# A change to a kernel

A Trainium2 kernel in Tile for eight cores. Each change is traced through the code before it is run; then its result is given, and at the end why.

## The inputs

From the reference program:

~~~python
kernel_name = 'mk_sandwich_d1_jaxref_r8_531cce'
~~~

The reference program's inputs, by name, type and shape, before any split over the cores:

~~~text
L0_attn_x: bfloat16 [4, 1024, 128]
L0_attn_wq: bfloat16 [128, 32]
L0_attn_bq: bfloat16 [32]
L0_attn_wqc: bfloat16 [32, 0]
L0_attn_bqc: bfloat16 [0]
L0_attn_wqr: bfloat16 [128, 128]
L0_attn_bqr: bfloat16 [128]
L0_attn_wkv: bfloat16 [128, 32]
L0_attn_bkv: bfloat16 [32]
L0_attn_wkr: bfloat16 [128, 128]
L0_attn_bkr: bfloat16 [128]
L0_attn_wkc: bfloat16 [32, 0]
L0_attn_bkc: bfloat16 [0]
L0_attn_wv: bfloat16 [32, 128]
L0_attn_bv: bfloat16 [128]
L0_attn_wo: bfloat16 [128, 128]
L0_attn_bo: bfloat16 [128]
L0_ffn_ln_scale: bfloat16 [128]
L0_ffn_ln_bias: bfloat16 [128]
L0_ffn_gate_w: bfloat16 [8, 128]
L0_ffn_Wg: bfloat16 [8, 128, 256]
L0_ffn_Wu: bfloat16 [8, 128, 256]
L0_ffn_Wd: bfloat16 [8, 256, 128]
L0_ffn_sWg: bfloat16 [128, 256]
L0_ffn_sWu: bfloat16 [128, 256]
L0_ffn_sWd: bfloat16 [256, 128]
~~~

## The kernel

This version passes the check below.

~~~python
import math
import numpy as np
import ml_dtypes
import concourse.bass as bass
import concourse.tile as tile
from concourse import mybir
F32 = mybir.dt.float32
BF16 = mybir.dt.bfloat16
ACT = mybir.ActivationFunctionType
ALU = mybir.AluOpType
NE = 8
SCALE = 1.0 / math.sqrt(8.0)
def input_shard_spec():
    return {"L0_attn_x": (("core_a", "core_b"), None, None)}
def _tables():
    inv = 1.0 / 10000.0 ** (np.arange(0, 128, 2, dtype=np.float32) / 128)
    ang = np.arange(1024, dtype=np.float32)[:, None] * inv[None, :]
    emb = np.concatenate([ang, ang], axis=-1)
    cos = np.cos(emb).T.astype(np.float32)
    sin = np.sin(emb).T.astype(np.float32)
    sin[:64] *= -1.0
    cs = np.stack([cos, sin], axis=1)
    own = cs.reshape(128, 2, 4, 2, 2, 64)
    csk = cs.reshape(128, 2, 4, 256)
    csm = np.stack([np.concatenate([csk, own[:, :, :, :, h, :].reshape(128, 2, 4, 128)], axis=3).transpose(0, 2, 1, 3)
                    for h in range(2)])
    i = np.arange(128)[:, None] % 64
    k = np.arange(128)[None, :]
    ml = np.stack([np.where((k - 64 * h >= 1) & (np.minimum(k - 64 * h - 1, 63) == i), -30000.0, 0.0) for h in range(2)])
    mr = (i >= np.arange(64)[None, :]).astype(np.float32)
    dm = np.concatenate([ml, np.stack([mr, mr])], axis=2)
    bf = ml_dtypes.bfloat16
    return csm.astype(bf), dm.astype(bf)
def kernel(tc, ins, outs):
    nc = tc.nc
    out = outs[0]
    g = {k: ins["L0_" + k] for k in (
        "attn_x", "attn_wqr", "attn_bqr", "attn_wkv", "attn_bkv", "attn_wkr", "attn_bkr",
        "attn_wv", "attn_bv", "attn_wo", "attn_bo", "ffn_ln_scale", "ffn_ln_bias",
        "ffn_gate_w", "ffn_Wg", "ffn_Wu", "ffn_Wd", "ffn_sWg", "ffn_sWu", "ffn_sWd")}
    x = g["attn_x"]
    csm_np, dm_np = _tables()
    csm_d = nc.inline_tensor(csm_np, name="csm_tab")
    dm_d = nc.inline_tensor(dm_np, name="dm_tab")
    idb_d = nc.inline_tensor(np.eye(128).astype(ml_dtypes.bfloat16), name="idb_tab")
    idf_d = nc.inline_tensor(np.eye(128).astype(np.float32), name="idf_tab")
    pm = np.zeros((128, 8), np.float32)
    for p in range(128):
        pm[p, (p // 8) % 8] = 1.0
    pm_d = nc.inline_tensor(np.repeat(pm[:, :, None], 128, axis=2).astype(ml_dtypes.bfloat16), name="pm_tab")
    half = nc.sync.partition_id() % 2
    half_pe = nc.tensor.partition_id() % 2
    from contextlib import ExitStack
    with ExitStack() as es:
        cst = es.enter_context(tc.sbuf_pool(name="cst", bufs=1))
        wrk = es.enter_context(tc.sbuf_pool(name="wrk", bufs=2))
        hpool = es.enter_context(tc.sbuf_pool(name="hp", bufs=4))
        ppool = es.enter_context(tc.sbuf_pool(name="pp", bufs=8))
        big = es.enter_context(tc.psum_pool(name="big", bufs=2))
        accp = es.enter_context(tc.psum_pool(name="accp", bufs=1))
        gup = es.enter_context(tc.psum_pool(name="gup", bufs=2))
        sml = es.enter_context(tc.psum_pool(name="sml", bufs=1))
        def T(shape, dt, name):
            return cst.tile(shape, dt, name=name)
        xk = T([128, 8, 128], BF16, "xk")
        xr = x[0].rearrange("(j p) e -> p j e", p=128)
        idb = T([128, 128], BF16, "idb")
        wk = T([128, 192], BF16, "wk")
        wq = T([128, 192], BF16, "wq")
        csm = T([128, 4, 2, 384], BF16, "csm")
        brow = T([128, 4, 192], BF16, "brow")
        oneb = T([128, 256], BF16, "oneb")
        rowb = T([10, 128], BF16, "rowb")
        wkv = T([128, 128], BF16, "wkv")
        wv = T([128, 128], BF16, "wv")
        xo = T([128, 4, 128], BF16, "xo")
        dm = T([128, 192], BF16, "dm")
        pmk = T([128, 8, 128], BF16, "pmk")
        idf = T([128, 128], F32, "idf")
        wob = T([128, 128], BF16, "wob")
        bo1 = T([1, 128], BF16, "bo1")
        vz = T([128, 8, 4, 160], BF16, "vz")
        epsc = T([128, 1], F32, "epsc")
        dum = T([128, 1], F32, "dum")
        nc.vector.memset(epsc[:], 1e-5)
        nc.vector.memset(oneb[:], 1.0)
        nc.gpsimd.memset(brow[:].bitcast(F32), 0.0)
        nc.gpsimd.memset(wkv[:], 0.0)
        nc.gpsimd.memset(wv[:], 0.0)
        dps = gup.tile([128, 512], F32, name="dps", tag="gu")
        for n in range(15):
            nc.tensor.matmul(dps[:, 0:256], lhsT=oneb[:, 0:128], rhs=oneb[:], start=True, stop=True)
        for j in range(8):
            nc.vector.memset(vz[:, j].bitcast(F32), 0.0)
        nc.sync.dma_start(out=xk[:, 0:2, :], in_=xr[:, 0:2, :])
        nc.scalar.activation(dum[:], epsc[:], ACT.Sqrt)
        nc.sync.dma_start(out=xk[:, 2:4, :], in_=xr[:, 2:4, :])
        nc.sync.dma_start(out=wk[:, 0:128], in_=g["attn_wkr"][:, :])
        nc.gpsimd.dma_start(out=brow[0:1, 0, 0:128], in_=g["attn_bkr"][:].unsqueeze(0))
        nc.gpsimd.dma_start(out=brow[0:1, 1, 0:128], in_=g["attn_bqr"][:].unsqueeze(0))
        nc.sync.dma_start(out=wq[:, 0:128], in_=g["attn_wqr"][:, :])
        nc.scalar.dma_start(out=xk[:, 4:8, :], in_=xr[:, 4:8, :])
        nc.scalar.dma_start(out=idb[:], in_=idb_d[:, :])
        nc.gpsimd.dma_start(out=brow[0:1, 2, 0:32], in_=g["attn_bkv"][:].unsqueeze(0))
        nc.gpsimd.dma_start(out=brow[0:1, 3, 0:128], in_=g["attn_bv"][:].unsqueeze(0))
        nc.sync.dma_start(out=csm[:, 0], in_=csm_d[bass.ds(half, 1), :, 0].squeeze(0))
        nc.scalar.dma_start(out=wkv[:, 0:32], in_=g["attn_wkv"][:, :])
        nc.sync.dma_start(out=csm[:, 1], in_=csm_d[bass.ds(half, 1), :, 1].squeeze(0))
        nc.sync.dma_start(out=wv[0:32, :], in_=g["attn_wv"][:, :])
        nc.sync.dma_start(out=pmk[:], in_=pm_d[:, :, :])
        nc.sync.dma_start(out=csm[:, 2:4], in_=csm_d[bass.ds(half, 1), :, 2:4].squeeze(0))
        nc.sync.dma_start(out=dm[:], in_=dm_d[bass.ds(half, 1), :, :].squeeze(0))
        nc.sync.dma_start(out=wob[:], in_=g["attn_wo"][:, :])
        nc.sync.dma_start(out=bo1[:], in_=g["attn_bo"][:].unsqueeze(0))
        nc.sync.dma_start(out=rowb[0:8, :], in_=g["ffn_gate_w"][:, :])
        nc.sync.dma_start(out=rowb[8:9, :], in_=g["ffn_ln_scale"][:].unsqueeze(0))
        nc.sync.dma_start(out=rowb[9:10, :], in_=g["ffn_ln_bias"][:].unsqueeze(0))
        xov = x[0].rearrange("(c a h r) e -> h a r c e", a=2, h=2, r=64)
        for a in range(2):
            nc.sync.dma_start(out=xo[64 * a:64 * a + 64, :, :], in_=xov[bass.ds(half, 1), a].squeeze(0))
        nc.sync.dma_start(out=idf[:], in_=idf_d[:, :])
        WG = T([128, 9, 256], BF16, "WG")
        WU = T([128, 9, 256], BF16, "WU")
        WD = T([128, 9, 2, 128], BF16, "WD")
        nc.sync.dma_start(out=WG[:, 8, :], in_=g["ffn_sWg"][:, :])
        nc.sync.dma_start(out=WU[:, 8, :], in_=g["ffn_sWu"][:, :])
        nc.sync.dma_start(out=WD[:, 8], in_=g["ffn_sWd"][:, :].rearrange("(i p) d -> p i d", p=128))
        nc.sync.dma_start(out=WG[:, 0:8, :], in_=g["ffn_Wg"].rearrange("n e i -> e n i"))
        nc.sync.dma_start(out=WU[:, 0:8, :], in_=g["ffn_Wu"].rearrange("n e i -> e n i"))
        for i in range(2):
            nc.sync.dma_start(out=WD[:, 0:8, i, :], in_=g["ffn_Wd"][:, 128 * i:128 * i + 128, :].rearrange("n p d -> p n d"))
        st = T([128, 8, 6], F32, "st")
        mv = T([128, 8, 2], F32, "mv")
        rs = T([128, 8], F32, "rs")
        sd = T([128, 8], F32, "sd")
        xn = T([128, 8, 128], BF16, "xn")
        xnT = T([128, 8, 128], BF16, "xnT")
        xnv = xnT[:].rearrange("p j (h r) -> p j h r", h=2)
        kq = T([128, 4, 384], BF16, "kq")
        qz = T([128, 8, 512], BF16, "qz")
        ckv = T([128, 1024], BF16, "ckv")
        gelus = []
        def st_stats(s):
            for j in (2 * s, 2 * s + 1):
                nc.vector.bn_stats(st[:, j, :], xk[:, j, :])
            for j in (2 * s, 2 * s + 1):
                nc.vector.bn_aggr(mv[:, j, :], st[:, j, :])
            sl = slice(2 * s, 2 * s + 2)
            nc.scalar.activation(sd[:, sl], mv[:, sl, 1], ACT.Sqrt, bias=epsc[:])
        def st_norm(s):
            sl = slice(2 * s, 2 * s + 2)
            nc.vector.reciprocal(rs[:, sl], sd[:, sl])
            tp = accp.tile([128, 2, 128], BF16, name="tp", tag="acc")
            for i in range(2):
                j = 2 * s + i
                nc.vector.tensor_scalar(xn[:, j, :], xk[:, j, :], mv[:, j, 0:1], rs[:, j:j + 1], ALU.subtract, ALU.mult)
                nc.tensor.transpose(tp[:, i, :], xn[:, j, :], idb[:])
            nc.scalar.copy(xnT[:, sl, :], tp[:])
        def st_mm(s):
            bb = gup.tile([128, 512], F32, name="bb", tag="gu")
            ab = big.tile([128, 2, 512], F32, name="ab", tag="big")
            cv = sml.tile([128, 256], F32, name="cv", tag="sml")
            for (dst, i) in ((bb, 1), (ab, 0)):
                for (w_, n, c0, wd, rhs) in ((wk, 0, 0, 256, xnT[:, 2 * s:2 * s + 2, :]),
                                             (wq, 1, 256, 128, xnv[:, 2 * s:2 * s + 2, bass.ds(half_pe, 1), :])):
                    o = dst[:, c0:c0 + wd] if i else dst[:, 0, c0:c0 + wd]
                    nc.tensor.matmul(o, lhsT=w_[:, 64 * i:64 * i + 128], rhs=rhs, start=True, stop=False)
                    nc.tensor.matmul(o, lhsT=brow[:, n, 64 * i:64 * i + 128], rhs=oneb[:, 0:wd], start=False, stop=True)
            bt = wrk.tile([128, 384], BF16, name="bt")
            t1 = wrk.tile([128, 384], BF16, name="t1")
            t2 = wrk.tile([128, 384], BF16, name="t2")
            nc.scalar.copy(bt[:], bb[:, 0:384])
            nc.gpsimd.tensor_tensor(t2[:], bt[:], csm[:, s, 1, :], ALU.mult)
            nc.vector.tensor_tensor(t1[:], ab[:, 0, 0:384], csm[:, s, 0, :], ALU.mult)
            nc.vector.tensor_add(t1[:], t1[:], t2[:])
            gelus.append(nc.scalar.activation(kq[:, s, :], t1[:], ACT.Gelu))
            nc.vector.tensor_tensor(qz[:, :, 128 * s:128 * s + 128], kq[:, s, 256:384].unsqueeze(1).to_broadcast([128, 8, 128]), pmk[:], ALU.mult)
            nc.tensor.matmul(cv[:], lhsT=wkv[:], rhs=xnT[:, 2 * s:2 * s + 2, :], start=True, stop=False)
            nc.tensor.matmul(cv[:], lhsT=brow[:, 2, 0:128], rhs=oneb[:], start=False, stop=True)
            gelus.append(nc.scalar.activation(ckv[:, 256 * s:256 * s + 256], cv[:], ACT.Gelu))
        def st_v(s):
            vv = accp.tile([128, 2, 128], F32, name="vv", tag="acc")
            for i in range(2):
                j = 2 * s + i
                nc.tensor.matmul(vv[:, i, :], lhsT=ckv[:, 128 * j:128 * j + 128], rhs=wv[:], start=True, stop=True)
            for i in range(2):
                j = 2 * s + i
                nc.scalar.copy(vz[:, j].rearrange("p r (m w) -> p r m w", w=40)[:, :, :, 0:8],
                               vv[:, i, :].rearrange("p (r m d) -> p r m d", r=4, m=4))
        nc.gpsimd.tensor_copy(wk[:, 128:192], wk[:, 0:64])
        nc.gpsimd.tensor_copy(brow[0:1, 0:2, 128:192], brow[0:1, 0:2, 0:64])
        nc.gpsimd.tensor_copy(wq[:, 128:192], wq[:, 0:64])
        st_stats(0)
        st_stats(1)
        st_norm(0)
        st_stats(2)
        st_mm(0)
        st_norm(1)
        st_stats(3)
        st_mm(1)
        st_norm(2)
        st_v(0)
        st_mm(2)
        st_norm(3)
        st_v(1)
        st_mm(3)
        st_v(2)
        st_v(3)
        em = T([128, 4, 32], BF16, "em")
        ones = T([128, 128], F32, "ones")
        mhalf = T([128, 8], F32, "mhalf")
        ebase = T([128, 8], F32, "ebase")
        mr8 = T([128, 4, 8], F32, "mr8")
        nc.gpsimd.memset(em[:], 0.0)
        for m in range(4):
            nc.gpsimd.memset(em[:, m, 8 * m:8 * m + 8], 1.0)
        nc.gpsimd.memset(ones[:], 1.0)
        nc.gpsimd.memset(mhalf[:], -0.5)
        nc.gpsimd.memset(ebase[:], math.e)
        nc.gpsimd.memset(mr8[:], 3.0e38)
        wst = T([128, 6], F32, "wst")
        wmv = T([128, 2], F32, "wmv")
        wo32 = T([128, 128], F32, "wo32")
        bo32 = T([1, 128], F32, "bo32")
        colb = T([128, 10], F32, "colb")
        gws = T([128, 8], F32, "gws")
        gwl = T([128, 8], F32, "gwl")
        gcb = T([128, 8], F32, "gcb")
        bst = T([1, 6], F32, "bst")
        bmv = T([1, 2], F32, "bmv")
        bvc = T([128, 1], F32, "bvc")
        def consts():
            nc.vector.bn_stats(wst[:], wob[:])
            nc.vector.bn_aggr(wmv[:], wst[:])
            nc.vector.tensor_scalar(wo32[:], wob[:], wmv[:, 0:1], None, ALU.subtract)
            nc.vector.bn_stats(bst[:], bo1[:])
            nc.vector.bn_aggr(bmv[:], bst[:])
            nc.vector.tensor_scalar(bo32[:], bo1[:], bmv[:, 0:1], None, ALU.subtract)
            cb_ps = sml.tile([128, 10], BF16, name="cb_ps", tag="sml")
            nc.tensor.transpose(cb_ps[:], rowb[:], idb[0:10, 0:10])
            nc.vector.tensor_copy(colb[:], cb_ps[:])
            bc_ps = sml.tile([128, 1], F32, name="bc_ps", tag="sml")
            nc.tensor.matmul(bc_ps[:], lhsT=brow[:, 3, 0:128], rhs=oneb[:, 0:1], start=True, stop=True)
            nc.vector.tensor_copy(bvc[:], bc_ps[:])
            bw_ps = sml.tile([1, 128], F32, name="bw_ps", tag="sml")
            nc.tensor.matmul(bw_ps[:], lhsT=bvc[:], rhs=wo32[:], start=True, stop=True)
            nc.vector.tensor_add(bo32[:], bo32[:], bw_ps[:])
            nc.vector.tensor_scalar(gws[:], colb[:, 0:8], colb[:, 8:9], None, ALU.mult)
            nc.vector.tensor_scalar(gwl[:], colb[:, 0:8], colb[:, 9:10], None, ALU.mult)
            gc_ps = sml.tile([128, 8], F32, name="gc_ps", tag="sml")
            nc.tensor.matmul(gc_ps[:], lhsT=ones[:], rhs=gwl[:], start=True, stop=True)
            nc.vector.tensor_copy(gcb[:], gc_ps[:])
        yb = [T([128, 128], BF16, f"yb{c}") for c in range(4)]
        ev = [T([128, 8, 128], BF16, f"ev{c}") for c in range(4)]
        cc = es.enter_context(tc.collective(replica_groups=[list(range(8))], shared_outs=[e_[:] for e_ in ev], sems=4))
        ov = out.rearrange("b (c a h r) e -> c a h r b e", a=2, h=2, r=64)
        def share(c):
            inc = cc.remote_dma_broadcast_einops(ev[c][:], yb[c][:], remote_sem=cc.sems[c], repeat="R p f -> S p R f")
            cc.wait_inc(cc.sems[c], inc, acquire=[ev[c][:]])
            for a in range(2):
                for h in range(2):
                    eng = nc.scalar if c == 3 and a == 1 else nc.sync
                    eng.dma_start(out=ov[c, a, h], in_=ev[c][64 * a:64 * a + 64].rearrange("r (b h) e -> r h b e", h=2)[:, h])
        def groups_of(c):
            per_m = [[(m, j, 2 * c if j <= 2 * c else 2 * c + 1, 128 if j <= 2 * c else 64) for j in range(2 * c + 2)] for m in range(4)]
            if c == 0:
                gs = [per_m[0] + per_m[1], per_m[2] + per_m[3]]
            elif c == 1:
                gs = per_m
            elif c == 2:
                gs = []
                for h in range(2):
                    gs += [per_m[2 * h][0:4], per_m[2 * h + 1][0:4], per_m[2 * h][4:6] + per_m[2 * h + 1][4:6]]
            else:
                gs = []
                for m in range(4):
                    gs += [per_m[m][0:4], per_m[m][4:8]]
            res = []
            for gr in gs:
                o, lst = 0, []
                for (m, j, q0, w) in gr:
                    lst.append((m, j, q0, w, o))
                    o += w
                res.append((lst, o))
            return res
        def emit_scores(c, lst, W):
            Ps = []
            for rp in range(2):
                S = big.tile([128, 2, 512], F32, name="S", tag="big")
                P = ppool.tile([128, 2, 512], BF16, name="P")
                for (m, j, q0, w, off) in lst:
                    for i in range(2):
                        pe(nc.tensor.matmul(S[:, i, off:off + w],
                                            lhsT=kq[64 * i:64 * i + 64, j // 2, 128 * (j % 2):128 * (j % 2) + 128],
                                            rhs=qz[64 * i:64 * i + 64, 4 * rp + m, 64 * q0:64 * q0 + w], start=True, stop=(j < 2 * c),
                                            skip_group_check=True))
                    if j >= 2 * c:
                        for i in range(2):
                            pe(nc.tensor.matmul(S[:, i, off:off + 64], lhsT=dm[64 * i:64 * i + 64, 0:128], rhs=dm[64 * i:64 * i + 64, 128:192],
                                                start=False, stop=True, skip_group_check=True))
                ei = nc.scalar.activation(P[:, :, 0:W], S[:, :, 0:W], ACT.Exp, scale=SCALE)
                if c == 0:
                    for gi_ in gelus:
                        tc.add_manual_dep(ei.ins, gi_.ins.name, mybir.DependencyInfo(mybir.DependencyClass.NoSync, mybir.DependencyReason.DATA),
                                          reason="table order")
                Ps.append(P)
                yield Ps
        accs, started = {}, {}
        last_pe = [None]
        NOSYNC = mybir.DependencyInfo(mybir.DependencyClass.NoSync, mybir.DependencyReason.DATA)
        def pe(inst):
            if not state["exps_done"]:
                if last_pe[0] is not None:
                    tc.add_manual_dep(inst.ins, last_pe[0].ins.name, NOSYNC, reason="PE order")
                last_pe[0] = inst
            return inst
        def emit_av(c, lst, Ps, last):
            if c not in accs:
                accs[c] = accp.tile([128, 2, 128], F32, name="acc", tag="acc")
                started[c] = [False] * 4
            acc = accs[c]
            for idx, (m, j, q0, w, off) in enumerate(lst):
                c0 = 64 * (q0 - 2 * c)
                for t in range(2):
                    for r in range(4):
                        lw = vz[:, j, r, 32 * m:32 * m + 32] if t == 0 else em[:, m, :]
                        pe(nc.tensor.matmul(acc[32 * r:32 * r + 32, t, c0:128], lhsT=lw, rhs=Ps[r % 2][:, r // 2, off:off + w],
                                            start=not started[c][r], stop=(last and idx == len(lst) - 1 and t == 1),
                                            skip_group_check=True))
                        started[c][r] = True
        def ln_stats(src, name):
            s6 = wrk.tile([128, 6], F32, name=name + "s6")
            m2 = wrk.tile([128, 2], F32, name=name + "m2")
            v = wrk.tile([128, 1], F32, name=name + "v")
            r_ = wrk.tile([128, 1], F32, name=name + "r")
            nc.vector.bn_stats(s6[:], src)
            nc.vector.bn_aggr(m2[:], s6[:])
            nc.vector.tensor_scalar(v[:], m2[:, 1:2], 1e-5, None, ALU.add)
            nc.gpsimd.tensor_tensor(r_[:], v[:], mhalf[:, 0:1], ALU.pow)
            return m2, r_
        state = {"exps_done": False}
        fs = {}
        def warm(n):
            d = gup.tile([128, 512], F32, name="dps", tag="gu")
            for _ in range(n):
                nc.tensor.matmul(d[:, 0:512], lhsT=qz[:, 0, 0:128], rhs=qz[:, 1, :], start=True, stop=True)
        def chain(c):
            f = fs[c] = {}
            rden = wrk.tile([128, 128], F32, name="rden")
            oT = wrk.tile([128, 128], F32, name="oT")
            if c < 3:
                oa = wrk.tile([128, 2, 128], F32, name="oa")
                nc.vector.tensor_copy(oa[:], accs[c][:])
                yield
            else:
                oa = accs[c]
            nc.vector.reciprocal(rden[:, 0:64], oa[:, 1, 0:64])
            yield
            nc.vector.reciprocal(rden[:, 64:128], oa[:, 1, 64:128])
            nc.vector.tensor_mul(oT[:], oa[:, 0, :], rden[:])
            yield
            a_ps = sml.tile([128, 128], F32, name="a_ps", tag="sml")
            nc.tensor.matmul(a_ps[:], lhsT=oT[:], rhs=wo32[:], start=True, stop=False)
            nc.tensor.matmul(a_ps[:], lhsT=ones[0:1, :], rhs=bo32[:], start=False, stop=True)
            a_sb = wrk.tile([128, 128], F32, name="a_sb")
            nc.scalar.copy(a_sb[:], a_ps[:])
            yield
            m2, r_ = ln_stats(a_sb[:], "a")
            yield
            x1 = f["x1"] = wrk.tile([128, 128], F32, name="x1")
            nc.vector.scalar_tensor_tensor(x1[:], in0=a_sb[:], scalar=r_[:], in1=xo[:, c, :], op0=ALU.mult, op1=ALU.add)
            m1, r1 = ln_stats(x1[:], "b")
            yield
            xf = wrk.tile([128, 128], F32, name="xf")
            nc.vector.tensor_scalar(xf[:], x1[:], m1[:, 0:1], r1[:], ALU.subtract, ALU.mult)
            rv = wrk.tile([128, 1], F32, name="rv")
            r2 = wrk.tile([128, 1], F32, name="r2")
            nc.gpsimd.tensor_tensor(rv[:], r1[:], r1[:], ALU.mult)
            nc.gpsimd.tensor_tensor(rv[:], rv[:], m1[:, 1:2], ALU.mult)
            nc.gpsimd.tensor_scalar(rv[:], rv[:], 1.0, 1e-5, ALU.mult, ALU.add)
            nc.gpsimd.tensor_tensor(r2[:], rv[:], mhalf[:, 0:1], ALU.pow)
            yield
            xfp = sml.tile([128, 128], F32, name="xfp", tag="sml")
            nc.tensor.transpose(xfp[:], xf[:], idf[:])
            xfT = wrk.tile([128, 128], F32, name="xfT")
            xfb = f["xfb"] = wrk.tile([128, 128], BF16, name="xfb")
            nc.vector.tensor_copy(xfT[:], xfp[:])
            if c < 3:
                nc.gpsimd.tensor_copy(xfb[:], xfT[:])
            else:
                nc.scalar.copy(xfb[:], xfp[:])
            yield
            lg = wrk.tile([128, 8], F32, name="lg")
            t8 = wrk.tile([128, 8], F32, name="t8")
            ex = wrk.tile([128, 8], F32, name="ex")
            lg_ps = sml.tile([128, 8], F32, name="lg_ps", tag="sml")
            nc.tensor.matmul(lg_ps[:], lhsT=xfT[:], rhs=gws[:], start=True, stop=True)
            nc.vector.scalar_tensor_tensor(lg[:], in0=lg_ps[:], scalar=r2[:], in1=gcb[:], op0=ALU.mult, op1=ALU.add)
            nc.vector.max(t8[:], lg[:])
            z = wrk.tile([128, 1], F32, name="z")
            if state["exps_done"]:
                nc.vector.tensor_scalar(ex[:], lg[:], t8[:, 0:1], None, ALU.subtract)
                nc.gpsimd.tensor_tensor(ex[:], ebase[:], ex[:], ALU.pow)
                nc.vector.reduce_sum(z[:], ex[:], axis=mybir.AxisListType.X)
            else:
                nmx = wrk.tile([128, 1], F32, name="nmx")
                nc.vector.tensor_scalar(nmx[:], t8[:, 0:1], -1.0, None, ALU.mult)
                nc.scalar.activation(ex[:], lg[:], ACT.Exp, bias=nmx[:], accum_out=z[:])
            nsel = wrk.tile([128, 8], F32, name="nsel")
            w = f["w"] = wrk.tile([128, 8], F32, name="w")
            s2 = wrk.tile([128, 1], F32, name="s2")
            nc.vector.tensor_copy(mr8[:, c, 0:2], t8[:, 0:2])
            nc.vector.match_replace(out=nsel[:], in_to_replace=mr8[:, c, :], in_values=lg[:], imm_value=3.0e38)
            yield
            nc.vector.scalar_tensor_tensor(w[:], in0=nsel[:], scalar=3.0e38, in1=ex[:], op0=ALU.is_equal, op1=ALU.mult)
            nc.vector.reduce_sum(s2[:], w[:], axis=mybir.AxisListType.X)
            nc.vector.scalar_tensor_tensor(s2[:], in0=z[:], scalar=1e-5, in1=s2[:], op0=ALU.mult, op1=ALU.add)
            nc.vector.reciprocal(s2[:], s2[:])
            nc.vector.tensor_scalar(w[:], w[:], s2[:], None, ALU.mult)
            yield
        def experts(c):
            f = fs[c]
            fo = wrk.tile([128, 128], F32, name="fo")
            hs = []
            def down():
                y = (gup if state["exps_done"] else sml).tile([128, 2, 128], F32, name="y", tag="gu" if state["exps_done"] else "sml")
                for n, (e, h1) in enumerate(hs):
                    for i in range(2):
                        pe(nc.tensor.matmul(y[:, n, :], lhsT=h1[:, 128 * i:128 * i + 128], rhs=WD[:, e, i, :], start=(i == 0), stop=(i == 1)))
                for n, (e, h1) in enumerate(hs):
                    if e == 8:
                        nc.vector.tensor_copy(fo[:], y[:, n, :])
                    else:
                        nc.vector.scalar_tensor_tensor(fo[:], in0=y[:, n, :], scalar=f["w"][:, e:e + 1], in1=fo[:], op0=ALU.mult, op1=ALU.add)
                hs.clear()
            todo = [8, 0, 1, 2, 3, 4, 5, 6, 7]
            while todo and not state["exps_done"]:
                e = todo.pop(0)
                if len(hs) == 2:
                    e_, h_ = hs.pop(0)
                    y = sml.tile([128, 128], F32, name="y1", tag="sml")
                    for i in range(2):
                        pe(nc.tensor.matmul(y[:], lhsT=h_[:, 128 * i:128 * i + 128], rhs=WD[:, e_, i, :], start=(i == 0), stop=(i == 1)))
                    if e_ == 8:
                        nc.vector.tensor_copy(fo[:], y[:])
                    else:
                        nc.vector.scalar_tensor_tensor(fo[:], in0=y[:], scalar=f["w"][:, e_:e_ + 1], in1=fo[:], op0=ALU.mult, op1=ALU.add)
                gu = gup.tile([128, 512], F32, name="gu", tag="gu")
                for k_, W_ in ((0, WG), (1, WU)):
                    for i in range(2):
                        pe(nc.tensor.matmul(gu[:, 256 * k_ + 128 * i:256 * k_ + 128 * i + 128], lhsT=W_[:, e, 128 * i:128 * i + 128], rhs=f["xfb"][:],
                                            start=True, stop=True))
                th = hpool.tile([128, 256], BF16, name="th")
                h1 = hpool.tile([128, 256], BF16, name="h1")
                nc.scalar.activation(th[:], gu[:, 0:256], ACT.Tanh, scale=0.5)
                nc.vector.scalar_tensor_tensor(h1[:], in0=th[:], scalar=1.0, in1=gu[:, 0:256], op0=ALU.add, op1=ALU.mult)
                nc.vector.scalar_tensor_tensor(h1[:], in0=h1[:], scalar=0.5, in1=gu[:, 256:512], op0=ALU.mult, op1=ALU.mult)
                hs.append((e, h1))
                yield
            pairs = [todo[i:i + 2] for i in range(0, len(todo), 2)]
            nxt = []
            for pair in pairs:
                gu = big.tile([128, 2, 512], F32, name="gu2", tag="big")
                n2 = len(pair)
                for n, e in enumerate(pair):
                    for k_, W_ in ((0, WG), (1, WU)):
                        for i in range(2):
                            nc.tensor.matmul(gu[:, n, 256 * k_ + 128 * i:256 * k_ + 128 * i + 128], lhsT=W_[:, e, 128 * i:128 * i + 128], rhs=f["xfb"][:],
                                             start=True, stop=True)
                if hs:
                    down()
                hs.extend(nxt)
                th = hpool.tile([128, 2, 256], BF16, name="th2")
                h1 = hpool.tile([128, 2, 256], BF16, name="h2")
                nc.scalar.activation(th[:, 0:n2], gu[:, 0:n2, 0:256], ACT.Silu)
                nc.vector.tensor_mul(h1[:, 0:n2], th[:, 0:n2], gu[:, 0:n2, 256:512])
                nxt = [(e, h1[:, n]) for n, e in enumerate(pair)]
                yield
            if hs:
                down()
            if nxt:
                hs.extend(nxt)
                down()
            m3, r3 = ln_stats(fo[:], "c")
            nc.vector.tensor_scalar(fo[:], fo[:], m3[:, 0:1], r3[:], ALU.subtract, ALU.mult)
            nc.vector.tensor_add(yb[c][:], fo[:], f["x1"][:])
            share(c)
            yield
        def step(q):
            while q:
                try:
                    next(q[0])
                    return True
                except StopIteration:
                    q.pop(0)
            return False
        def ffn_ready(c):
            yield from chain(c)
            eq.append(experts(c))
        cq, eq = [], []
        sets = [(c, lst, W, gi == len(groups_of(c)) - 1) for c in range(4) for gi, (lst, W) in enumerate(groups_of(c))]
        consts()
        avq = []
        def flush_av(u):
            if avq and (u is None or avq[0][0] <= u):
                _, c, lst, Ps, last = avq.pop(0)
                emit_av(c, lst, Ps, last)
                if last:
                    cq.append(ffn_ready(c))
        u = 0
        for (c, lst, W, lastg) in sets:
            for rp, Ps in enumerate(emit_scores(c, lst, W)):
                flush_av(u)
                step(cq)
                step(eq)
                u += 1
            h = (len(lst) + 1) // 2
            avq.append((u + 1, c, lst[:h], Ps, False))
            avq.append((u + 2, c, lst[h:], Ps, lastg))
        while avq:
            flush_av(None)
        state["exps_done"] = True
        while cq:
            step(cq)
        while eq:
            step(eq)
~~~

## The check

Each version is built for the chip and then run in the instruction-level simulator with its race detector on. The run must end, and the outputs must be finite and agree with the reference within bounds. A version can fail by a data race, a semaphore race, a deadlock, NaN or inf, wrong values, a read of memory that it has not written, or a refusal by the build. The simulator fills memory that was never written with NaN and refuses most reads of bytes that still belong to an earlier tile. Tile gives a tile its slot at its first write; tiles of one tag take their slots in the order in which the code first writes them, while other ready work may be reordered; a deadlock over slots is found when the kernel is built.

## Change 1, to the kernel above

~~~diff
--- before.py
+++ after.py
@@ -227,6 +227,7 @@
         gwl = T([128, 8], F32, "gwl")
         gcb = T([128, 8], F32, "gcb")
         bst = T([1, 6], F32, "bst")
+        bob = T([128, 128], F32, "bob")
         bmv = T([1, 2], F32, "bmv")
         bvc = T([128, 1], F32, "bvc")
         def consts():
@@ -245,6 +246,9 @@
             bw_ps = sml.tile([1, 128], F32, name="bw_ps", tag="sml")
             nc.tensor.matmul(bw_ps[:], lhsT=bvc[:], rhs=wo32[:], start=True, stop=True)
             nc.vector.tensor_add(bo32[:], bo32[:], bw_ps[:])
+            bb_ps = sml.tile([128, 128], F32, name="bb_ps", tag="sml")
+            nc.tensor.matmul(bb_ps[:], lhsT=ones[0:1, :], rhs=bo32[:], start=True, stop=True)
+            nc.vector.tensor_copy(bob[:], bb_ps[:])
             nc.vector.tensor_scalar(gws[:], colb[:, 0:8], colb[:, 8:9], None, ALU.mult)
             nc.vector.tensor_scalar(gwl[:], colb[:, 0:8], colb[:, 9:10], None, ALU.mult)
             gc_ps = sml.tile([128, 8], F32, name="gc_ps", tag="sml")
@@ -306,13 +310,7 @@
                 Ps.append(P)
                 yield Ps
         accs, started = {}, {}
-        last_pe = [None]
-        NOSYNC = mybir.DependencyInfo(mybir.DependencyClass.NoSync, mybir.DependencyReason.DATA)
         def pe(inst):
-            if not state["exps_done"]:
-                if last_pe[0] is not None:
-                    tc.add_manual_dep(inst.ins, last_pe[0].ins.name, NOSYNC, reason="PE order")
-                last_pe[0] = inst
             return inst
         def emit_av(c, lst, Ps, last):
             if c not in accs:
@@ -338,189 +336,279 @@
             nc.vector.tensor_scalar(v[:], m2[:, 1:2], 1e-5, None, ALU.add)
             nc.gpsimd.tensor_tensor(r_[:], v[:], mhalf[:, 0:1], ALU.pow)
             return m2, r_
-        state = {"exps_done": False}
         fs = {}
-        def warm(n):
-            d = gup.tile([128, 512], F32, name="dps", tag="gu")
-            for _ in range(n):
-                nc.tensor.matmul(d[:, 0:512], lhsT=qz[:, 0, 0:128], rhs=qz[:, 1, :], start=True, stop=True)
-        def chain(c):
-            f = fs[c] = {}
-            rden = wrk.tile([128, 128], F32, name="rden")
-            oT = wrk.tile([128, 128], F32, name="oT")
-            if c < 3:
-                oa = wrk.tile([128, 2, 128], F32, name="oa")
-                nc.vector.tensor_copy(oa[:], accs[c][:])
-                yield
-            else:
-                oa = accs[c]
-            nc.vector.reciprocal(rden[:, 0:64], oa[:, 1, 0:64])
-            yield
-            nc.vector.reciprocal(rden[:, 64:128], oa[:, 1, 64:128])
-            nc.vector.tensor_mul(oT[:], oa[:, 0, :], rden[:])
-            yield
-            a_ps = sml.tile([128, 128], F32, name="a_ps", tag="sml")
-            nc.tensor.matmul(a_ps[:], lhsT=oT[:], rhs=wo32[:], start=True, stop=False)
-            nc.tensor.matmul(a_ps[:], lhsT=ones[0:1, :], rhs=bo32[:], start=False, stop=True)
-            a_sb = wrk.tile([128, 128], F32, name="a_sb")
-            nc.scalar.copy(a_sb[:], a_ps[:])
-            yield
-            m2, r_ = ln_stats(a_sb[:], "a")
+        work = []
+        finals = []
+        def front(c, src, f):
+            m2, r_ = ln_stats(src, "a")
             yield
             x1 = f["x1"] = wrk.tile([128, 128], F32, name="x1")
-            nc.vector.scalar_tensor_tensor(x1[:], in0=a_sb[:], scalar=r_[:], in1=xo[:, c, :], op0=ALU.mult, op1=ALU.add)
+            nc.vector.scalar_tensor_tensor(x1[:], in0=src, scalar=r_[:], in1=xo[:, c, :], op0=ALU.mult, op1=ALU.add)
             m1, r1 = ln_stats(x1[:], "b")
             yield
-            xf = wrk.tile([128, 128], F32, name="xf")
+            xf = f["xf"] = wrk.tile([128, 128], F32, name="xf")
             nc.vector.tensor_scalar(xf[:], x1[:], m1[:, 0:1], r1[:], ALU.subtract, ALU.mult)
             rv = wrk.tile([128, 1], F32, name="rv")
-            r2 = wrk.tile([128, 1], F32, name="r2")
+            r2 = f["r2"] = wrk.tile([128, 1], F32, name="r2")
             nc.gpsimd.tensor_tensor(rv[:], r1[:], r1[:], ALU.mult)
             nc.gpsimd.tensor_tensor(rv[:], rv[:], m1[:, 1:2], ALU.mult)
             nc.gpsimd.tensor_scalar(rv[:], rv[:], 1.0, 1e-5, ALU.mult, ALU.add)
             nc.gpsimd.tensor_tensor(r2[:], rv[:], mhalf[:, 0:1], ALU.pow)
             yield
-            xfp = sml.tile([128, 128], F32, name="xfp", tag="sml")
-            nc.tensor.transpose(xfp[:], xf[:], idf[:])
-            xfT = wrk.tile([128, 128], F32, name="xfT")
-            xfb = f["xfb"] = wrk.tile([128, 128], BF16, name="xfb")
-            nc.vector.tensor_copy(xfT[:], xfp[:])
-            if c < 3:
-                nc.gpsimd.tensor_copy(xfb[:], xfT[:])
-            else:
-                nc.scalar.copy(xfb[:], xfp[:])
-            yield
-            lg = wrk.tile([128, 8], F32, name="lg")
-            t8 = wrk.tile([128, 8], F32, name="t8")
-            ex = wrk.tile([128, 8], F32, name="ex")
-            lg_ps = sml.tile([128, 8], F32, name="lg_ps", tag="sml")
-            nc.tensor.matmul(lg_ps[:], lhsT=xfT[:], rhs=gws[:], start=True, stop=True)
-            nc.vector.scalar_tensor_tensor(lg[:], in0=lg_ps[:], scalar=r2[:], in1=gcb[:], op0=ALU.mult, op1=ALU.add)
+        def project(oT):
+            a_ps = sml.tile([128, 128], F32, name="a_ps", tag="sml")
+            nc.tensor.matmul(a_ps[:], lhsT=oT[:], rhs=wo32[:], start=True, stop=True)
+            a_sb = wrk.tile([128, 128], F32, name="a_sb")
+            nc.vector.tensor_add(a_sb[:], a_ps[:], bob[:])
+            return a_sb
+        def logits(c, f):
+            lg = f["lg"] = wrk.tile([128, 8], F32, name="lg")
+            t8 = f["t8"] = wrk.tile([128, 8], F32, name="t8")
+            lg_ps = f["lg_ps"]
+            nc.vector.scalar_tensor_tensor(lg[:], in0=lg_ps[:], scalar=f["r2"][:], in1=gcb[:], op0=ALU.mult, op1=ALU.add)
             nc.vector.max(t8[:], lg[:])
-            z = wrk.tile([128, 1], F32, name="z")
-            if state["exps_done"]:
-                nc.vector.tensor_scalar(ex[:], lg[:], t8[:, 0:1], None, ALU.subtract)
-                nc.gpsimd.tensor_tensor(ex[:], ebase[:], ex[:], ALU.pow)
-                nc.vector.reduce_sum(z[:], ex[:], axis=mybir.AxisListType.X)
-            else:
-                nmx = wrk.tile([128, 1], F32, name="nmx")
-                nc.vector.tensor_scalar(nmx[:], t8[:, 0:1], -1.0, None, ALU.mult)
-                nc.scalar.activation(ex[:], lg[:], ACT.Exp, bias=nmx[:], accum_out=z[:])
-            nsel = wrk.tile([128, 8], F32, name="nsel")
+        def select(c, f):
+            nsel = f["nsel"] = wrk.tile([128, 8], F32, name="nsel")
+            nc.vector.tensor_copy(mr8[:, c, 0:2], f["t8"][:, 0:2])
+            nc.vector.match_replace(out=nsel[:], in_to_replace=mr8[:, c, :], in_values=f["lg"][:], imm_value=3.0e38)
+        def weights(f, ex, z):
             w = f["w"] = wrk.tile([128, 8], F32, name="w")
             s2 = wrk.tile([128, 1], F32, name="s2")
-            nc.vector.tensor_copy(mr8[:, c, 0:2], t8[:, 0:2])
-            nc.vector.match_replace(out=nsel[:], in_to_replace=mr8[:, c, :], in_values=lg[:], imm_value=3.0e38)
-            yield
-            nc.vector.scalar_tensor_tensor(w[:], in0=nsel[:], scalar=3.0e38, in1=ex[:], op0=ALU.is_equal, op1=ALU.mult)
+            nc.vector.scalar_tensor_tensor(w[:], in0=f["nsel"][:], scalar=3.0e38, in1=ex[:], op0=ALU.is_equal, op1=ALU.mult)
             nc.vector.reduce_sum(s2[:], w[:], axis=mybir.AxisListType.X)
             nc.vector.scalar_tensor_tensor(s2[:], in0=z[:], scalar=1e-5, in1=s2[:], op0=ALU.mult, op1=ALU.add)
             nc.vector.reciprocal(s2[:], s2[:])
             nc.vector.tensor_scalar(w[:], w[:], s2[:], None, ALU.mult)
-            yield
-        def experts(c):
+        def chain(c, oa):
+            f = fs[c] = {}
+            rden = wrk.tile([128, 128], F32, name="rden")
+            oT = wrk.tile([128, 128], F32, name="oT")
+            nc.vector.reciprocal(rden[:, 0:64], oa[:, 1, 0:64])
+            yield
+            yield
+            nc.vector.reciprocal(rden[:, 64:128], oa[:, 1, 64:128])
+            nc.vector.tensor_mul(oT[:], oa[:, 0, :], rden[:])
+            yield
+            yield
+            yield
+            a_sb = project(oT)
+            fr = front(c, a_sb[:], f)
+            next(fr)
+            yield
+            yield
+            next(fr)
+            yield
+            yield
+            next(fr)
+            yield
+            yield
+            xfp = sml.tile([128, 128], F32, name="xfp", tag="sml")
+            nc.tensor.transpose(xfp[:], f["xf"][:], idf[:])
+            xfT = wrk.tile([128, 128], F32, name="xfT")
+            xfb = f["xfb"] = wrk.tile([128, 128], BF16, name="xfb")
+            nc.vector.tensor_copy(xfT[:], xfp[:])
+            nc.gpsimd.tensor_copy(xfb[:], xfT[:])
+            yield
+            work.extend((c, e) for e in (8, 0, 1, 2, 3, 4, 5, 6, 7))
+            f["fo"] = [wrk.tile([128, 128], F32, name=f"fo{n}") for n in range(2)]
+            f["used"] = [False, False]
+            yield
+            lg_ps = f["lg_ps"] = sml.tile([128, 8], F32, name="lg_ps", tag="sml")
+            nc.tensor.matmul(lg_ps[:], lhsT=xfT[:], rhs=gws[:], start=True, stop=True)
+            logits(c, f)
+            nmx = wrk.tile([128, 1], F32, name="nmx")
+            nc.vector.tensor_scalar(nmx[:], f["t8"][:, 0:1], -1.0, None, ALU.mult)
+            select(c, f)
+            yield
+            ex = wrk.tile([128, 8], F32, name="ex")
+            z = wrk.tile([128, 1], F32, name="z")
+            nc.scalar.activation(ex[:], f["lg"][:], ACT.Exp, bias=nmx[:], accum_out=z[:])
+            yield
+            yield
+            yield
+            weights(f, ex, z)
+            yield
+        def add_y(f, n, e, y):
+            fo, used = f["fo"][n], f["used"]
+            if e == 8:
+                nc.vector.tensor_copy(fo[:], y)
+            elif not used[n]:
+                nc.vector.tensor_scalar(fo[:], y, f["w"][:, e:e + 1], None, ALU.mult)
+            else:
+                nc.vector.scalar_tensor_tensor(fo[:], in0=y, scalar=f["w"][:, e:e + 1], in1=fo[:], op0=ALU.mult, op1=ALU.add)
+            used[n] = True
+        def down(y, h_, e_):
+            for i in range(2):
+                nc.tensor.matmul(y, lhsT=h_[:, 128 * i:128 * i + 128], rhs=WD[:, e_, i, :], start=(i == 0), stop=(i == 1))
+        def gate_up(o, c, e):
+            for k_, W_ in ((0, WG), (1, WU)):
+                for i in range(2):
+                    nc.tensor.matmul(o[:, 256 * k_ + 128 * i:256 * k_ + 128 * i + 128], lhsT=W_[:, e, 128 * i:128 * i + 128], rhs=fs[c]["xfb"][:],
+                                     start=True, stop=True)
+        def final(c):
             f = fs[c]
-            fo = wrk.tile([128, 128], F32, name="fo")
-            hs = []
-            def down():
-                y = (gup if state["exps_done"] else sml).tile([128, 2, 128], F32, name="y", tag="gu" if state["exps_done"] else "sml")
-                for n, (e, h1) in enumerate(hs):
-                    for i in range(2):
-                        pe(nc.tensor.matmul(y[:, n, :], lhsT=h1[:, 128 * i:128 * i + 128], rhs=WD[:, e, i, :], start=(i == 0), stop=(i == 1)))
-                for n, (e, h1) in enumerate(hs):
-                    if e == 8:
-                        nc.vector.tensor_copy(fo[:], y[:, n, :])
-                    else:
-                        nc.vector.scalar_tensor_tensor(fo[:], in0=y[:, n, :], scalar=f["w"][:, e:e + 1], in1=fo[:], op0=ALU.mult, op1=ALU.add)
-                hs.clear()
-            todo = [8, 0, 1, 2, 3, 4, 5, 6, 7]
-            while todo and not state["exps_done"]:
-                e = todo.pop(0)
-                if len(hs) == 2:
-                    e_, h_ = hs.pop(0)
-                    y = sml.tile([128, 128], F32, name="y1", tag="sml")
-                    for i in range(2):
-                        pe(nc.tensor.matmul(y[:], lhsT=h_[:, 128 * i:128 * i + 128], rhs=WD[:, e_, i, :], start=(i == 0), stop=(i == 1)))
-                    if e_ == 8:
-                        nc.vector.tensor_copy(fo[:], y[:])
-                    else:
-                        nc.vector.scalar_tensor_tensor(fo[:], in0=y[:], scalar=f["w"][:, e_:e_ + 1], in1=fo[:], op0=ALU.mult, op1=ALU.add)
-                gu = gup.tile([128, 512], F32, name="gu", tag="gu")
-                for k_, W_ in ((0, WG), (1, WU)):
-                    for i in range(2):
-                        pe(nc.tensor.matmul(gu[:, 256 * k_ + 128 * i:256 * k_ + 128 * i + 128], lhsT=W_[:, e, 128 * i:128 * i + 128], rhs=f["xfb"][:],
-                                            start=True, stop=True))
-                th = hpool.tile([128, 256], BF16, name="th")
-                h1 = hpool.tile([128, 256], BF16, name="h1")
-                nc.scalar.activation(th[:], gu[:, 0:256], ACT.Tanh, scale=0.5)
-                nc.vector.scalar_tensor_tensor(h1[:], in0=th[:], scalar=1.0, in1=gu[:, 0:256], op0=ALU.add, op1=ALU.mult)
-                nc.vector.scalar_tensor_tensor(h1[:], in0=h1[:], scalar=0.5, in1=gu[:, 256:512], op0=ALU.mult, op1=ALU.mult)
-                hs.append((e, h1))
-                yield
-            pairs = [todo[i:i + 2] for i in range(0, len(todo), 2)]
-            nxt = []
-            for pair in pairs:
-                gu = big.tile([128, 2, 512], F32, name="gu2", tag="big")
-                n2 = len(pair)
-                for n, e in enumerate(pair):
-                    for k_, W_ in ((0, WG), (1, WU)):
-                        for i in range(2):
-                            nc.tensor.matmul(gu[:, n, 256 * k_ + 128 * i:256 * k_ + 128 * i + 128], lhsT=W_[:, e, 128 * i:128 * i + 128], rhs=f["xfb"][:],
-                                             start=True, stop=True)
-                if hs:
-                    down()
-                hs.extend(nxt)
-                th = hpool.tile([128, 2, 256], BF16, name="th2")
-                h1 = hpool.tile([128, 2, 256], BF16, name="h2")
-                nc.scalar.activation(th[:, 0:n2], gu[:, 0:n2, 0:256], ACT.Silu)
-                nc.vector.tensor_mul(h1[:, 0:n2], th[:, 0:n2], gu[:, 0:n2, 256:512])
-                nxt = [(e, h1[:, n]) for n, e in enumerate(pair)]
-                yield
-            if hs:
-                down()
-            if nxt:
-                hs.extend(nxt)
-                down()
+            fo = f["fo"][0]
+            if f["used"][1]:
+                nc.vector.tensor_add(fo[:], fo[:], f["fo"][1][:])
             m3, r3 = ln_stats(fo[:], "c")
+            yield
             nc.vector.tensor_scalar(fo[:], fo[:], m3[:, 0:1], r3[:], ALU.subtract, ALU.mult)
             nc.vector.tensor_add(yb[c][:], fo[:], f["x1"][:])
             share(c)
             yield
+        tq, hq = [], []
+        def unit_experts():
+            new, y = None, None
+            if work:
+                c, e = work.pop(0)
+                gu = gup.tile([128, 512], F32, name="gu", tag="gu")
+                gate_up(gu, c, e)
+                th = hpool.tile([128, 256], BF16, name="th")
+                nc.scalar.activation(th[:], gu[:, 0:256], ACT.Tanh, scale=0.5)
+                new = (c, e, gu, th)
+            if hq:
+                c2, e2, h2 = hq.pop(0)
+                y = sml.tile([128, 128], F32, name="y1", tag="sml")
+                down(y[:], h2, e2)
+            if tq:
+                product()
+            if y is not None:
+                add_y(fs[c2], 0, e2, y[:])
+                if e2 == 7:
+                    finals.append(final(c2))
+            if new:
+                tq.append(new)
+        def product():
+            c1, e1, gu1, th1 = tq.pop(0)
+            h1 = hpool.tile([128, 256], BF16, name="h1")
+            nc.vector.scalar_tensor_tensor(h1[:], in0=th1[:], scalar=1.0, in1=gu1[:, 0:256], op0=ALU.add, op1=ALU.mult)
+            nc.vector.scalar_tensor_tensor(h1[:], in0=h1[:], scalar=0.5, in1=gu1[:, 256:512], op0=ALU.mult, op1=ALU.mult)
+            hq.append((c1, e1, h1))
         def step(q):
             while q:
                 try:
-                    next(q[0])
-                    return True
+                    return next(q[0]) or 0
                 except StopIteration:
                     q.pop(0)
-            return False
-        def ffn_ready(c):
-            yield from chain(c)
-            eq.append(experts(c))
-        cq, eq = [], []
+            return 0
         sets = [(c, lst, W, gi == len(groups_of(c)) - 1) for c in range(4) for gi, (lst, W) in enumerate(groups_of(c))]
         consts()
         avq = []
+        cq = []
         def flush_av(u):
             if avq and (u is None or avq[0][0] <= u):
                 _, c, lst, Ps, last = avq.pop(0)
                 emit_av(c, lst, Ps, last)
-                if last:
-                    cq.append(ffn_ready(c))
-        u = 0
-        for (c, lst, W, lastg) in sets:
-            for rp, Ps in enumerate(emit_scores(c, lst, W)):
-                flush_av(u)
+                if last and c < 3:
+                    oa = wrk.tile([128, 2, 128], F32, name="oa")
+                    nc.vector.tensor_copy(oa[:], accs[c][:])
+                    cq.append(chain(c, oa))
+        EN = mybir.EngineType
+        with tc.manual_schedule(engines={EN.DVE, EN.PE, EN.Activation, EN.Pool}):
+            u = 0
+            for (c, lst, W, lastg) in sets:
+                for rp, Ps in enumerate(emit_scores(c, lst, W)):
+                    flush_av(u)
+                    step(cq)
+                    step(cq)
+                    unit_experts()
+                    step(finals)
+                    u += 1
+                h = (len(lst) + 1) // 2
+                avq.append((u + 1, c, lst[:h], Ps, False))
+                avq.append((u + 2, c, lst[h:], Ps, lastg))
+            while avq:
+                flush_av(None)
+            while cq:
                 step(cq)
+            def tail_experts(c, items):
+                f = fs[c]
+                pairs = [items[i:i + 2] for i in range(0, len(items), 2)]
+                ys = []
+                def load(pair):
+                    gu = big.tile([128, 2, 512], F32, name="gu2", tag="big")
+                    for n, e in enumerate(pair):
+                        gate_up(gu[:, n], c, e)
+                    th = hpool.tile([128, 2, 256], BF16, name="th2")
+                    nc.scalar.activation(th[:, 0:len(pair)], gu[:, 0:len(pair), 0:256], ACT.Silu)
+                    return pair, gu, th
+                def sums():
+                    for n, e, y in ys.pop(0):
+                        add_y(f, n, e, y)
+                nxt = load(pairs.pop(0)) if pairs else None
+                mine = [h for h in hq if h[0] == c]
+                if mine:
+                    y = gup.tile([128, 2, 128], F32, name="y", tag="gu")
+                    for n, (_, e_, h_) in enumerate(mine):
+                        down(y[:, n, :], h_, e_)
+                    ys.append([(n, e_, y[:, n, :]) for n, (_, e_, h_) in enumerate(mine)])
+                while nxt:
+                    pair, gu, th = nxt
+                    n2 = len(pair)
+                    nxt = load(pairs.pop(0)) if pairs else None
+                    h1 = hpool.tile([128, 2, 256], BF16, name="h2")
+                    nc.vector.tensor_mul(h1[:, 0:n2], th[:, 0:n2], gu[:, 0:n2, 256:512])
+                    y = gup.tile([128, 2, 128], F32, name="y", tag="gu")
+                    for n, e in enumerate(pair):
+                        down(y[:, n, :], h1[:, n], e)
+                    yield
+                    while len(ys) == 1 and "w" not in f:
+                        yield
+                    if ys:
+                        sums()
+                        yield
+                    ys.append([(n, e, y[:, n, :]) for n, e in enumerate(pair)])
+                while "w" not in f:
+                    yield
+                while ys:
+                    sums()
+                yield from final(c)
+            def tail_chain(c, warm):
+                f = fs[c] = {}
+                rden = wrk.tile([128, 128], F32, name="rden")
+                oT = wrk.tile([128, 128], F32, name="oT")
+                oa = accs[c]
+                nc.vector.reciprocal(rden[:, 0:64], oa[:, 1, 0:64])
+                nc.vector.reciprocal(rden[:, 64:128], oa[:, 1, 64:128])
+                nc.vector.tensor_mul(oT[:], oa[:, 0, :], rden[:])
+                warm(3)
+                a_sb = project(oT)
+                for _ in front(c, a_sb[:], f):
+                    yield 1
+                xfp = sml.tile([128, 128], F32, name="xfp", tag="sml")
+                nc.tensor.transpose(xfp[:], f["xf"][:], idf[:])
+                yield 1
+                xfT = wrk.tile([128, 128], F32, name="xfT")
+                xfb = f["xfb"] = wrk.tile([128, 128], BF16, name="xfb")
+                nc.vector.tensor_copy(xfT[:], xfp[:])
+                nc.scalar.copy(xfb[:], xfp[:])
+                f["fo"] = [wrk.tile([128, 128], F32, name=f"fo{n}") for n in range(2)]
+                f["used"] = [False, False]
+                lg_ps = f["lg_ps"] = sml.tile([128, 8], F32, name="lg_ps", tag="sml")
+                nc.tensor.matmul(lg_ps[:], lhsT=xfT[:], rhs=gws[:], start=True, stop=True)
+                eq.append(tail_experts(c, [8, 0, 1, 2, 3, 4, 5, 6, 7]))
+                yield 1
+                logits(c, f)
+                ex = wrk.tile([128, 8], F32, name="ex")
+                z = wrk.tile([128, 1], F32, name="z")
+                nc.vector.tensor_scalar(ex[:], f["lg"][:], f["t8"][:, 0:1], None, ALU.subtract)
+                nc.gpsimd.tensor_tensor(ex[:], ebase[:], ex[:], ALU.pow)
+                select(c, f)
+                yield 2
+                nc.vector.reduce_sum(z[:], ex[:], axis=mybir.AxisListType.X)
+                weights(f, ex, z)
+                yield 0
+            def warm(n):
+                d = gup.tile([128, 512], F32, name="dps", tag="gu")
+                for _ in range(n):
+                    nc.tensor.matmul(d[:, 0:512], lhsT=qz[:, 0, 0:128], rhs=qz[:, 1, :], start=True, stop=True)
+            left = [e for (c_, e) in work]
+            while tq:
+                product()
+            eq = finals + [tail_experts(2, left)]
+            cq = [tail_chain(3, warm)]
+            while cq:
+                for _ in range(step(cq)):
+                    step(eq)
+            while eq:
                 step(eq)
-                u += 1
-            h = (len(lst) + 1) // 2
-            avq.append((u + 1, c, lst[:h], Ps, False))
-            avq.append((u + 2, c, lst[h:], Ps, lastg))
-        while avq:
-            flush_av(None)
-        state["exps_done"] = True
-        while cq:
-            step(cq)
-        while eq:
-            step(eq)
~~~

### Trace

1. The diff, hunk by hunk.
 - Constants: adds `bob` [128,128] F32 in `cst`.
 - `consts()`: adds `bb_ps` (pool `sml`, one slot), a one-row matmul from `ones[0:1, :]` and `bo32`, and a copy to `bob`.
 - `pe()` no longer adds NoSync edges; `state`, `last_pe` and `NOSYNC` go.
 - `chain` and `experts` are split into `front`, `project`, `logits`, `select`, `weights`, `chain`, `add_y`, `down`, `gate_up`, `final`, `unit_experts` and `product`, over lists `work`, `tq`, `hq`, `finals`. `wrk` tags `fo0`, `fo1` replace `fo`.
 - The main loop runs under `tc.manual_schedule` for DVE, PE, Activation and Pool, with two `step(cq)` per unit.
 - A tail adds `tail_experts`, `tail_chain` and `warm`, using tags `big`, `gu`, `sml`, `th2`, `h2`.

2. Names. Does anything still read `state`, `last_pe` or `NOSYNC`? `emit_scores` builds its `DependencyInfo` inline and `pe` only returns `inst`, so none does. `eq` is read in `tail_chain` but assigned before `cq = [tail_chain(3, warm)]` is stepped. `warm` is defined before that line too.

3. `bob`. `ones` is memset and `bo32` is finished by `nc.vector.tensor_add(bo32[:], bo32[:], bw_ps[:])` before the new matmul. The product of a one-row column of ones with `bo32` is the bias on all 128 partitions. `project` then does `tensor_add(a_sb, a_ps, bob)`: one PSUM operand, legal on VectorE. `a_ps` now has `start=True, stop=True`, and the bias is added afterwards, the same sum. `bb_ps` sits between `bw_ps` and `gc_ps`, each read before the next is written.

4. Removed PE edges. Can the accumulating groups now be reordered? Scores put `start=True` for several column ranges in one bank, and the masked range adds a `start=False` matmul directly after. A start between the two would clear its bits: the Trainium skill's page on PSUM says a first matmul clears the whole bank on its quadrants. The name `manual_schedule` with PE listed reads as code order; its body is not printed. In code order, for each `m, j` the two banks `i` get their start, then their mask, then the next range begins. `emit_av` starts once per quadrant `r` with t=0, and t=1 finds its bits clear. The matmuls of one PE queue complete in order, so code order suffices.

5. With fixed orders, does every slot request follow its release in code order? First the units. c=0 has units 0–3, c=1 4–11, c=2 12–23, c=3 24–39. A group ending with u pushes AVs at u+1 and u+2, so the last AVs fall at units 6, 14 and 26. `P` of unit n replaces that of n-8, whose AV came by n-4; eight slots hold. `acc` has one slot: for c<3 the copy to `oa` is emitted straight after the last AV, before the next c's first AV.

6. Chain steps, two per unit. By yields: 1 reciprocal, 3 `oT`, 6 `project`, 8 `x1`, 10 `xf`, 12 `xfb`, 13 `work.extend`, 14 logits, 15 exponent, 18 `weights`.
 - Chain 0 starts in unit 6: `x1` unit 9, work unit 12, `weights` unit 14.
 - Chain 1 is queued in unit 14, but chain 0 takes both steps there; it starts in 15: `x1` 18, work 21, `weights` 23.
 - Chain 2 starts in 26: `x1` 29, `xfb` 31, work 32, `weights` 34.

7. Is `f["w"]` ever read before `weights`? An expert popped in unit u is multiplied in u+1 and goes down and into `add_y` in u+2. Expert 8 of c=0: 12, added 14 by a plain copy. Expert 0: 13, added 15, after `weights` in 14. c=1: expert 0 popped in 22, added 24, after 23. c=2: expert 0 popped in 33, added 35, after 34. No missing key and no unwritten read.

8. `wrk` has two slots per tag, so tile c+2 needs tile c finished. Expert 7 of c=0 is popped in 20, added in 22; `final(0)` runs in 22 and 23. `x1` of c=2 is written in 29, its `fo0` in 34, `w` in 34, `xfb` in 31 (c=0's last gate in 20). All follow. For c=1 expert 7: 29, added 31, final 31–32; the c=3 tiles come after unit 39. `fo1` of c=0 and c=1 is requested and never written, and `used[1]` stays False, so `final` never reads it; with slots given at first write it takes none.

9. PSUM inside a unit. `gu` of unit u takes the slot of u-2, freed by `product()` in u-1. The `sml` tile `y1` is written by `down`, then `product`, then read by `add_y`; no other `sml` tile comes between. `a_ps`, `xfp` and `lg_ps` are each written and read within one chain step. Hence the single slot never waits on something later.

10. The end of the loop. In unit 39 expert 6 of c=2 is popped (index 7), expert 5 is multiplied, expert 4 added. So `left` is [7], `hq` is [5], `tq` is [6]; the flush of `tq` makes `hq` [5, 6]. `finals` is empty after unit 33. All nine experts of c=2 are covered: 8, 0–4 added, 5 and 6 as `mine`, 7 as the pair. `mine` has two entries, matching `y` [128,2,128]. Expert 6 goes to `fo1` by the `not used[n]` branch, so it is written before any sum.

11. The tail's slots. `warm(3)` takes a `gu` slot after all gate tiles are consumed; nothing reads it. First `step(eq)`: gate pair [7] in `big`, `mine` into the second `gu` slot, then `y` of [7] takes `d`'s slot, which only the PE used earlier. The next steps sum, sum again and start `final(2)`, then share. Could `lg_ps` meet `xfp`? Both reads of `xfp` come before it, and the tail experts use only `gu` and `big`.

12. `tail_experts(3)` starts in chain step 5. Pairs are [8,0], [1,2], [3,4], [5,6], [7]. Trip 1: gates of two pairs in two `big` slots, `y` one, yield. Trip 2: the third gate follows the first product; `y` two. Then `len(ys) == 1 and "w" not in f` yields until chain step 7 runs `weights`, so the sums come after. In trip 3 `y` three takes the slot of `y` one, summed just before. Last trip [7] has n2 = 1, and the loop ends with the sums and `final(3)`. The Python loops terminate, since `while cq` finishes before `while eq`.

13. Values. Tanh form: (tanh(g/2)+1)·g·0.5·u equals Silu(g)·u of the tail. Splitting the sums over `fo0` and `fo1` and adding in `final` only changes order. In the tail `z` is `reduce_sum` of `ex` after the Pool power, and `weights` follows. `share(c)` is unchanged and is called in order 0, 1, 2, 3, one semaphore each. Pool reads only SBUF tiles (`xfT`, `rv`, `ex`, `ebase` among them).

14. Weighing. No slot request precedes its release, and no tile is read before its write. The riskiest access is `add_y` reading `f["w"]` and the reused `x1` slot; the unit counts close it, with `weights` in 14, 23 and 34 before 15, 24 and 35, and `while len(ys) == 1 and "w" not in f` in the tail. What stays open is the unprinted behaviour of `tc.manual_schedule`. The forecast is a pass.

Verdict before the run: it passes the check (chance of passing: 83 in 100).

### Result

The version passed the check.

## Why change 1 passed

A near version deadlocked:

~~~text
concourse.bass_interp.DeadlockException: Deadlock detected!
Tile acc_950 (needed by I-951, InstMatmult from kernel.py::325) is waiting for a slot of tag 'acc' (without tag= or offset=, a tile's tag is its name) of pool 'accp' (bufs=1); all of that tag's slots are held by acc_645.
If the tiles on a line above must be live at the same time, raise bufs= for their tag or give some of them another tag.
Core 0, ins I-952, InstMatmult from kernel.py::325 deadlocked waiting for instruction I-951, InstMatmult from kernel.py::325 to start in instruction I-952
[cut]
~~~

From that version to this one:

~~~diff
--- before.py
+++ after.py
@@ -380,12 +380,8 @@
             nc.vector.reciprocal(s2[:], s2[:])
             nc.vector.tensor_scalar(w[:], w[:], s2[:], None, ALU.mult)
-        def chain(c):
+        def chain(c, oa):
             f = fs[c] = {}
             rden = wrk.tile([128, 128], F32, name="rden")
             oT = wrk.tile([128, 128], F32, name="oT")
-            oa = wrk.tile([128, 2, 128], F32, name="oa")
-            nc.vector.tensor_copy(oa[:], accs[c][:])
-            yield
-            yield
             nc.vector.reciprocal(rden[:, 0:64], oa[:, 1, 0:64])
             yield
@@ -505,5 +501,7 @@
                 emit_av(c, lst, Ps, last)
                 if last and c < 3:
-                    cq.append(chain(c))
+                    oa = wrk.tile([128, 2, 128], F32, name="oa")
+                    nc.vector.tensor_copy(oa[:], accs[c][:])
+                    cq.append(chain(c, oa))
         EN = mybir.EngineType
         with tc.manual_schedule(engines={EN.DVE, EN.PE, EN.Activation, EN.Pool}):
~~~

`accp` has one slot for tag `acc`, so the tile of c+1 cannot be written until every read of `accs[c]` is done. The version holds because `flush_av` emits `nc.vector.tensor_copy(oa[:], accs[c][:])` straight after the last AV, before the next c's first AV: c=1's copy in unit 14, c=2's first AV in unit 15.

In the near version that copy was the first step of `chain(c)`. There chain 0 took 20 steps, two per unit from unit 6, so it filled units 6 to 15. Chain 1, queued in unit 14, could copy only in unit 16, after c=2's first AV in unit 15. Likely, then, `acc_950` is c=2's and `acc_645` c=1's; the message names the slot, not the c. The PE matmul I-951 waits for the copy. The copy stands on DVE behind unit 15's `add_y`, which needs `down` matmuls queued on PE behind I-951. That last link is likely, read from the code; the message shows only the slot wait.

The rule, from the message: a tile waits while all of its tag's slots are held. Dropping the two yields alone was not run: chain 1 would start in unit 15, so its copy would follow that unit's flush but stand on DVE before that unit's `add_y`, and the cycle above need not close. Tile found the deadlock at build, so nothing reached a chip.

The trace in hindsight. The forecast was right. Step 5 decided it: the copy is "emitted straight after the last AV, before the next c's first AV", exactly the placing the near version lacked, though the trace did not follow what moving it would do. Recounting units 0–39, last AVs at 6, 14 and 26, chain starts 6, 15 and 26, `weights` 14, 23 and 34, and the tail's steps gives the same numbers. Steps 4 and 14 rest on the unprinted body of `tc.manual_schedule`; the pass settles that this build finds no slot deadlock and that values hold in the simulator, and the near run's stuck PE matmul fits code order.

To carry over. When engines are put under a fixed code order, check for each one-slot PSUM tag that the copy releasing the tile is emitted before the next tile's first write. Count units when that copy sits inside a generator queued behind another.
